# A change to a kernel

A Trainium2 kernel in raw Bass. Each change is traced through the code before it is run; then its result is given, and at the end why.

## The inputs

From the reference program:

~~~python
kernel_name = 'mk_conv_preact_d2_conv_nchw8_r2_1a1ac5'
~~~

The reference program's inputs, by name, type and shape:

~~~text
x: float32 [2, 8, 256, 512]
L0_conv_Wq: float32 [8, 256, 256]
L0_conv_bq: float32 [8, 256]
L0_conv_q_conv_w: float32 [8, 8, 1, 7]
L0_conv_q_conv_b: float32 [8]
L0_conv_Wk: float32 [8, 256, 256]
L0_conv_bk: float32 [8, 256]
L0_conv_k_conv_w: float32 [8, 8, 1, 7]
L0_conv_k_conv_b: float32 [8]
L0_conv_Wv: float32 [8, 256, 256]
L0_conv_bv: float32 [8, 256]
L0_conv_v_conv_w: float32 [8, 8, 1, 7]
L0_conv_v_conv_b: float32 [8]
L0_conv_Wo: float32 [8, 256, 256]
L0_conv_bo: float32 [8, 256]
L0_conv_o_conv_w: float32 [8, 8, 1, 1]
L0_conv_o_conv_b: float32 [8]
L1_conv_weight: float32 [8, 8, 3, 3]
L1_conv_bias: float32 [8]
~~~

## The kernel

This version passes the check below. Parts that the changes do not touch are left out, as marked.

~~~python
import math
from contextlib import ExitStack
import numpy as np
import concourse.bass as bass
from concourse import mybir
FP32 = mybir.dt.float32
BF16 = mybir.dt.bfloat16
ALU = mybir.AluOpType
ACT = mybir.ActivationFunctionType
AX = mybir.AxisListType
B, C, F, W = 2, 8, 256, 512
P = 128
HEADS = 8
DH = F // HEADS
GROUPS = 4
CPG = C // GROUPS
FH = F // P
QKV = 3 * F
# ... lines 19 to 23 left out
WIN_UNROLL = 4
WPAD = WINDOWS * OW
YROWS = WPAD + 2 * PAD
KR = P // C
OR = KR - 3
# ... lines 29 to 53 left out
        used = [(h, at, k) for h in range(h0, h0 + n) for at, k in taps[h].items()]
        r0 = min(min(at[0] for _, at, _ in used), F - KR)
        assert max(at[0] for _, at, _ in used) < r0 + KR
# ... lines 57 to 71 left out
ENTRIES = SPHERE_SIDE.shape[1] // OR
CHUNK = 36
CHUNKS = -(-ENTRIES // CHUNK)
# ... lines 75 to 77 left out
    for i, (h0, n, r0, shifts, _) in enumerate(SPHERE_BLOCKS):
# ... lines 79 to 98 left out
def constants():
    cos, sin = rope_tables()
    part = np.arange(P)
# ... lines 102 to 111 left out
def allocators(nc, ctx):
    def sb(name, shape, dt=FP32):
        return ctx.enter_context(nc.sbuf_tensor(name, shape, dt))
    def ps(name, shape):
        return ctx.enter_context(nc.psum_tensor(name, shape, FP32))
# ... lines 117 to 125 stand in the diff
        GT = CPG * FH
        x = sb("p_x", [P, B * C * FH, W])
        xh = sb("p_xh", [P, B * C * FH, W], BF16)
        xl = sb("p_xl", [P, B * C * FH, W], BF16)
        stats = sb("p_stats", [P, B * GROUPS, GT * 6])
# ... lines 131 to 144 left out
        bias = [sb(f"p_bias{s}", [P, 2, QKV // 2]) for s in range(2)]
        WT = W // P
        y = [sb(f"p_y{s}", [P, 2, QKV // 2]) for s in range(WT)]
        acc = [ps(f"p_acc{s}", [P, 2, 512]) for s in range(WT)]
# ... lines 149 to 153 left out
        ones_set = sem("p_ones_set")
# ... lines 155 to 161 left out
        normed = sem("p_normed")
        x_hi = sem("p_x_hi")
        x_lo = sem("p_x_lo")
        acc_full = [sem(f"p_acc_full{s}") for s in range(2)]
        y_ready = [sem(f"p_y_ready{s}") for s in range(WT)]
        y_out = [sem(f"p_y_out{s}") for s in range(WT)]
        ORDER = [(b, g) for g in range(GROUPS) for b in range(B)]
# ... lines 169 to 175 stand in the diff
                             T["x"][b, g * CPG:(g + 1) * CPG].rearrange("c (f p) w -> p (c f) w", p=P)).then_inc(x_in[k], 16)
            sp.wait_ge(zero_set, 1)
# ... lines 178 to 193 left out
        def _(act):
# ... lines 195 to 204 left out
            def high_part(i, cc):
                act.wait_ge(w_in[cc], 16 * (i + 1))
                act.wait_ge(acc_full[cc], 1 + i * B * WT)
                nc.scalar.activation(wh[cc][:], w[cc][:], ACT.Copy).then_inc(wh_done, 1)
# ... lines 209 to 219 left out
        def _(pool):
            nc.gpsimd.memset(ones[:], 1.0 / P).then_inc(ones_set, 1)
            nc.gpsimd.memset(zero[:], 0.0).then_inc(zero_set, 1)
            with pool.Fori(0, C // 2) as i:
                for cc in range(2):
                    pool.wait_ge(wh_done, 2 * i + cc + 1)
# ... lines 226 to 232 stand in the diff
                for t in range(GT):
                    nc.vector.bn_stats(stats[:, b * GROUPS + g, 6 * t:6 * t + 6], x[:, t0 + t, :]).then_inc(tile_stats, 1)
# ... lines 235 to 259 left out
            with v.Fori(0, C // 2) as i:
                for cc in range(2):
                    v.wait_ge(bias_in[cc], 16 * (i + 1))
                    for b in range(B):
                        for t in range(WT):
                            n = (i * 2 + cc) * B + b
                            v.wait_ge(acc_full[cc], 1 + (i * B + b) * WT + t + 1)
                            v.wait_ge(y_out[t], 1 + 16 * n)
# ... lines 268 to 274 stand in the diff
            nc.tensor.matmul(acc[WT - 1][:, 0, B * GROUPS:2 * B * GROUPS], ones[:], mv[:, :, 1], start=True, stop=False).then_inc(stat_sums, 1)
            pe.wait_ge(group_stats, B * GROUPS + 2)
            nc.tensor.matmul(acc[WT - 1][:, 0, B * GROUPS:2 * B * GROUPS], ones[:], dev2[:], start=False, stop=True).then_inc(stat_sums, 1)
# ... lines 278 to 296 left out
def convolve(nc, T, Y, QK, V):
    with ExitStack() as ctx:
        sb, ps, sem = allocators(nc, ctx)
        KF = 2 * FH
# ... lines 301 to 308 left out
        turned = [sb(f"c_turned{s}", [P, KF, W]) for s in range(2)]
# ... lines 310 to 316 left out
        acc_full = [sem(f"c_acc_full{s}") for s in range(WIN_UNROLL)]
        qk_read = [sem(f"c_qk_read{s}") for s in range(WIN_UNROLL)]
        v_read = [sem(f"c_v_read{s}") for s in range(WIN_UNROLL)]
        v_stored = [sem(f"c_v_stored{s}") for s in range(WIN_UNROLL)]
# ... lines 321 to 330 left out
        block = ctx.enter_context(nc.Block())
        @block.sync
        def _(sp):
# ... lines 334 to 344 left out
            for b in range(B):
                with sp.Fori(0, WINDOWS // WIN_UNROLL) as i:
                    for s in range(WIN_UNROLL):
                        sp.wait_ge(acc_full[s], 1 + b * TURNS + i)
                        sp.dma_start(win[s][:], Y[b, bass.ds((i * WIN_UNROLL + s) * OW, KW)].rearrange("w c f -> (w c) f")
# ... lines 350 to 356 stand in the diff
                    for s in range(WIN_UNROLL):
                        pe.wait_ge(win_in[s], 16 * (b * TURNS + i + 1))
                        pe.wait_ge(qk_read[s], 1 + b * TURNS + i)
                        pe.wait_ge(v_read[s], 1 + b * TURNS + i)
                        for kf in range(KF):
                            nc.tensor.matmul(acc_qk[s][:, kf * C * OW:(kf + 1) * C * OW], win[s][:, kf * P:(kf + 1) * P],
                                             band[:, kf // FH, :], start=True, stop=True)
                        nc.tensor.matmul(acc_v[s][0:C * OW, 0:F], band[:, 2, :], win[s][:, 2 * F:3 * F],
# ... lines 365 to 371 stand in the diff
                    v.wait_ge(lo_done, b * C)
                with v.Fori(0, WINDOWS // WIN_UNROLL) as i:
# ... lines 374 to 396 left out
        def _(pool):
            for b in range(B):
                for o in range(C):
                    n = b * C + o
                    tab = [t[:].rearrange("p k (a w) -> p k a w", a=1).broadcast_to([P, 2, FH, W]) for t in (cos, sin)]
                    pool.wait_ge(turn_done, n + 1)
                    mine = qk[:, :, o, 0:W].rearrange("p (k f) w -> p k f w", k=2)
                    nc.gpsimd.tensor_tensor(mine, mine, tab[0], ALU.mult).then_inc(cos_done, 1)
                    other = turned[n % 2][:].rearrange("p (k f) w -> p k f w", k=2)
# ... lines 406 to 412 stand in the diff
                    for s in range(WIN_UNROLL):
                        act.wait_ge(acc_full[s], 1 + b * TURNS + i + 1)
                        act.wait_ge(v_stored[s], 1 + 16 * (b * TURNS + i))
# ... lines 416 to 433 left out
                act.wait_ge(lo_stored[s], 16 * B * C // 2)
def attend(nc, T, QK, V, Z):
# ... lines 436 to 624 stand in the diff
        NB = F // KR
        U = 4
        wmix = sb("r_wmix", [P, P])
        bmix = sb("r_bmix", [P, 1])
# ... lines 629 to 631 left out
        x1 = [sb(f"r_x1{s}", [P, W]) for s in range(U)]
        stats = sb("r_stats", [P, B, NB, 6])
# ... lines 634 to 636 left out
        acc = [ps(f"r_acc{s}", [P, W]) for s in range(U)]
        sums = ps("r_sums", [P, 2, B])
        consts_in = sem("r_consts_in")
# ... lines 640 to 648 stand in the diff
        dve = sem("r_dve")
        std_ready = sem("r_std_ready")
        s_stored = sem("r_s_stored")
# ... lines 652 to 657 stand in the diff
            for r in range(KR):
                sp.dma_start(wmix[r * C:(r + 1) * C, r * C:(r + 1) * C], T["w_mix"]).then_inc(consts_in, 16)
                sp.dma_start(bmix[r * C:(r + 1) * C], T["b_mix"]).then_inc(consts_in, 16)
            sp.dma_start(group[:], T["same_group"]).then_inc(consts_in, 16)
            for b in range(B):
# ... lines 663 to 671 stand in the diff
        def _(pool):
# ... lines 673 to 686 stand in the diff
            pe.wait_ge(dve, 3)
# ... lines 688 to 707 stand in the diff
            nc.vector.tensor_copy(small[:, 0, :], sums[:, 0, :]).then_inc(dve, 1)
            nc.vector.tensor_tensor(small[:, 1, :], mv[:, :, 0], sums[:, 0, :], ALU.subtract).then_inc(dve, 1)
# ... lines 710 to 714 left out
            nc.vector.reciprocal(out[:, :, 0], small[:, 5, :]).then_inc(dve, 1)
            v.wait_ge(dve, 5)
# ... lines 717 to 728 stand in the diff
            act.wait_ge(dve, 4)
            nc.scalar.activation(small[:, 5, :], small[:, 4, :], ACT.Sqrt).then_inc(std_ready, 1)
            act.wait_ge(dve, 6)
# ... lines 732 to 738 stand in the diff
        M = OR * C
        side = sb("s_side", [P, CHUNKS * CHUNK * OR])
        centre = sb("s_centre", [P, CHUNKS * CHUNK * OR])
# ... lines 742 to 746 left out
        mat_h = sb("s_mat_h", [P, CHUNKS * CHUNK, M], BF16)
        mat_l = sb("s_mat_l", [P, CHUNKS * CHUNK, M], BF16)
        bias = sb("s_bias", [M, 1])
        norm = sb("s_norm", [P, B, 2])
        raw = [sb(f"s_raw{s}", [P, XROW]) for s in range(B)]
        xn = [sb(f"s_xn{s}", [P, XROW]) for s in range(B)]
# ... lines 753 to 766 stand in the diff
        xh_done = [sem(f"s_xh_done{s}") for s in range(B)]
        xl_done = [sem(f"s_xl_done{s}") for s in range(B)]
# ... lines 769 to 774 stand in the diff
        block = ctx.enter_context(nc.Block())
        def blocks(engine):
            for first, count in SPHERE_RUNS:
# ... lines 778 to 787 left out
        def _(sp):
# ... lines 789 to 799 left out
            for at, h0, n, r0, shifts, e0 in blocks(sp):
                c0, cols = span(shifts)
# ... lines 802 to 809 left out
        def _(pool):
            for at, h0, n, r0, shifts, e0 in blocks(pool):
                for b in range(B):
                    pool.wait_ge(y_ready[b], at + 1)
                    pool.dma_start(out[b, :, bass.ds(h0, n)].rearrange("c h w -> h c w"),
                                   y[b][0:n * C]).then_inc(y_stored[b], 16)
            for b in range(B):
                pool.wait_ge(y_stored[b], 16 * BLOCKS)
        @block.scalar
        def _(act):
# ... lines 820 to 828 stand in the diff
                    act.wait_ge(raw_in[b], 16 * (at + 1))
                    act.wait_ge(xl_done[b], at)
                    nc.scalar.activation(xn[b][:, 0:cols], raw[b][:, 0:cols], ACT.Identity, bias=norm[:, b, 1:2],
                                         scale=norm[:, b, 0:1]).then_inc(xn_done[b], 1)
                    act.wait_ge(xn_done[b], at + 1)
                    act.wait_ge(acc_full[b], at)
# ... lines 835 to 841 stand in the diff
                    nc.vector.tensor_tensor(l_[0:k, o, :].rearrange("p (s c) -> p s c", c=C),
                                            w_[0:k, o, :].unsqueeze(1).broadcast_to([k, KR, C]),
# ... lines 844 to 853 stand in the diff
                    v.wait_ge(xh_done[b], at + 1)
                    nc.vector.tensor_tensor(xl[b][:, 0:cols], xn[b][:, 0:cols], xh[b][:, 0:cols], ALU.subtract).then_inc(xl_done[b], 1)
                for b in range(B):
# ... lines 857 to 859 left out
                    nc.vector.scalar_tensor_tensor(y[b][0:n * C], acc[b][0:n * C, :], bias[0:n * C], res[b][0:n * C],
                                                   ALU.add, ALU.add).then_inc(y_ready[b], 1)
        @block.tensor
        def _(pe):
# ... lines 864 to 876 stand in the diff
                    pe.wait_ge(y_ready[b], at)
                    for j, s in enumerate(shifts):
                        c0 = s - min(shifts)
# ... lines 880 to 883 left out
                        last = nc.tensor.matmul(acc[b][0:M, :], lo, xh[b][:, c0:c0 + W], start=False, stop=j == len(shifts) - 1)
                    last.then_inc(acc_full[b], 1)
def program(nc, T, out):
    def dram(name, shape, dt=FP32):
        return nc.dram_tensor(name, shape, dt).ap()
    Y = dram("Y", (B, YROWS, C, QKV))
    QK = dram("QK", (B, C, 2, 2, F, W), BF16)
    V = dram("V", (B, C, WPAD, F))
    Z = dram("Z", (B, F, C, W))
    X1 = dram("X1", (B, F, C, XROW))
    S = dram("S", (P, B, 2))
# ... lines 895 to 921 left out
    T, ins = {}, {}
# ... lines 923 to 925 left out
        T[name] = nc.dram_tensor("in_" + name, v.shape, mybir.dt.from_np(v.dtype), kind="ExternalInput").ap()
# ... lines 927 to 929 left out
~~~

## The check

Each version is built for the chip and then run in the instruction-level simulator with its race detector on. The run must end, and the outputs must be finite and agree with the reference within bounds. A version can fail by a data race, a semaphore race, a deadlock, NaN or inf, wrong values, a read of memory that it has not written, or a refusal by the build. The simulator fills memory that was never written with NaN and refuses most reads of bytes that still belong to an earlier tile.

## Change 1, to the kernel above

~~~diff
--- before.py
+++ after.py
@@ -117,9 +117,11 @@
     def sem(name):
         return ctx.enter_context(nc.semaphore(name))
     return sb, ps, sem
-def primed(engine, sems):
+def used(n):
+    return not isinstance(n, int) or n > 0
+def primed(engine, sems, n):
     for s in sems:
-        engine.sem_inc(s, 1)
+        engine.sem_inc(s, n)
 def project(nc, T, Y):
     with ExitStack() as ctx:
         sb, ps, sem = allocators(nc, ctx)
@@ -169,7 +171,7 @@
         block = ctx.enter_context(nc.Block())
         @block.sync
         def _(sp):
-            primed(sp, y_out)
+            primed(sp, y_out, 1)
             for k, (b, g) in enumerate(ORDER):
                 t0 = (b * C + g * CPG) * FH
                 sp.dma_start(x[:, t0:t0 + GT, :],
@@ -226,7 +228,7 @@
                     nc.gpsimd.tensor_tensor(wl[cc][:], w[cc][:], wh[cc][:], ALU.subtract).then_inc(w_split, 1)
         @block.vector
         def _(v):
-            primed(v, y_ready)
+            primed(v, y_ready, 1)
             for k, (b, g) in enumerate(ORDER):
                 t0 = (b * C + g * CPG) * FH
                 v.wait_ge(x_in[k], 16)
@@ -268,7 +270,7 @@
                             nc.vector.tensor_tensor(y[t][:], acc[t][:, :, 0:QKV // 2], bias[cc][:], ALU.add).then_inc(y_ready[t], 1)
         @block.tensor
         def _(pe):
-            primed(pe, acc_full)
+            primed(pe, acc_full, 1)
             pe.wait_ge(ones_set, 1)
             pe.wait_ge(group_stats, B * GROUPS)
             nc.tensor.matmul(acc[WT - 1][:, 0, 0:B * GROUPS], ones[:], mv[:, :, 0], start=True, stop=True)
@@ -350,7 +352,7 @@
                                      ).then_inc(win_in[s], 16)
         @block.tensor
         def _(pe):
-            primed(pe, acc_full)
+            primed(pe, acc_full, 1)
             pe.wait_ge(consts_in, 16 * NCONST)
             for b in range(B):
                 with pe.Fori(0, WINDOWS // WIN_UNROLL) as i:
@@ -365,7 +367,7 @@
                                          start=True, stop=True).then_inc(acc_full[s], 1)
         @block.vector
         def _(v):
-            primed(v, qk_read)
+            primed(v, qk_read, 1)
             v.wait_ge(consts_in, 16 * NCONST)
             for b in range(B):
                 if b:
@@ -406,7 +408,7 @@
                     nc.gpsimd.tensor_tensor(other, other, tab[1], ALU.mult).then_inc(sin_done, 1)
         @block.scalar
         def _(act):
-            primed(act, v_read + v_stored)
+            primed(act, v_read + v_stored, 1)
             act.wait_ge(consts_in, 16 * NCONST)
             for b in range(B):
                 with act.Fori(0, WINDOWS // WIN_UNROLL) as i:
@@ -436,189 +438,290 @@
     with ExitStack() as ctx:
         sb, ps, sem = allocators(nc, ctx)
         QT = W // P
-        PB = 4
-        HB = B * HEADS
-        STEPS = HB * QT
+        STEPS = HEADS * QT
+        CHANNELS = 2
+        UNITS = B * CHANNELS
+        ITERATIONS = C // CHANNELS
+        DV = DH + 1
+        KROWS = 3 * DH
+        SHIFTED = KROWS + 2
+        PROBS = 2
+        PARTS = 4
         ident = sb("a_ident", [P, P])
-        q = [sb(f"a_q{s}", [P, HEADS, W], BF16) for s in range(B)]
-        k = [sb(f"a_k{s}", [P, HEADS, W], BF16) for s in range(B)]
-        v = [sb(f"a_v{s}", [P, QT, F]) for s in range(B)]
-        wo = sb("a_wo", [P, FH, F])
-        bo = sb("a_bo", [P, FH])
-        negmax = sb("a_negmax", [P, 2 * QT])
-        total = sb("a_total", [P, 2 * QT])
-        inverse = sb("a_inverse", [P, 2 * QT])
-        prob = [sb(f"a_prob{s}", [P, W]) for s in range(PB)]
-        probT = [sb(f"a_probT{s}", [P, QT, W]) for s in range(2)]
-        o = [sb(f"a_o{s}", [P, QT, F]) for s in range(B)]
+        ident16 = sb("a_ident16", [P, P], BF16)
+        o = [sb(f"a_o{s}", [P, QT, F]) for s in range(2)]
+        q = [sb(f"a_q{u}", [SHIFTED, HEADS, W], BF16) for u in range(UNITS)]
+        k = [sb(f"a_k{u}", [SHIFTED, HEADS, W], BF16) for u in range(UNITS)]
+        v = [sb(f"a_v{s}", [P, QT, F]) for s in range(2)]
+        vp = [sb(f"a_vp{s}", [P, QT * HEADS, DV + DH], BF16) for s in range(2)]
+        wo = [sb(f"a_wo{s}", [P, FH, F]) for s in range(CHANNELS)]
+        bo = [sb(f"a_bo{s}", [P, FH]) for s in range(CHANNELS)]
+        negmax = [sb(f"a_negmax{u}", [P, STEPS]) for u in range(UNITS)]
+        maxparts = [sb(f"a_maxparts{u}", [P, 2 * HEADS, QT], BF16) for u in range(UNITS)]
+        maxrows = [sb(f"a_maxrows{u}", [2 * HEADS, W], BF16) for u in range(UNITS)]
+        prob = [sb(f"a_prob{s}", [P, QT, W]) for s in range(PROBS)]
+        ph = [sb(f"a_ph{s}", [P, QT, W], BF16) for s in range(PARTS)]
+        pl = [sb(f"a_pl{s}", [P, QT, W], BF16) for s in range(PARTS)]
+        inverse = [sb(f"a_inverse{s}", [P, QT]) for s in range(2)]
         oT = sb("a_oT", [P, FH, W])
         z = [sb(f"a_z{s}", [P, W]) for s in range(FH)]
-        score = [ps(f"a_score{s}", [P, W]) for s in range(PB)]
-        turn = [ps(f"a_turn{s}", [P, QT, P]) for s in range(2)]
-        mix = ps("a_mix", [P, 2, QT, DH])
+        row = [ps(f"a_row{s}", [P, W]) for s in range(2)]
+        col = [ps(f"a_col{s}", [P, W]) for s in range(2)]
+        mix = [ps(f"a_mix{s}", [P, QT, DV]) for s in range(2)]
+        turned = ps("a_turned", [2 * HEADS, W])
         out = ps("a_out", [P, W])
         const_in = sem("a_const_in")
-        qk_in = [sem(f"a_qk_in{s}") for s in range(B)]
-        v_in = [sem(f"a_v_in{s}") for s in range(B)]
-        wo_in = sem("a_wo_in")
-        score_full = sem("a_score_full")
+        ident16_set = sem("a_ident16_set")
+        ones_set = sem("a_ones_set")
+        qk_in = [sem(f"a_qk_in{u}") for u in range(UNITS)]
+        max_in = [sem(f"a_max_in{u}") for u in range(UNITS)]
+        v_in = [sem(f"a_v_in{s}") for s in range(2)]
+        wo_in = [sem(f"a_wo_in{s}") for s in range(CHANNELS)]
+        v_hi = sem("a_v_hi")
+        v_lo = sem("a_v_lo")
+        row_full = sem("a_row_full")
         max_done = sem("a_max_done")
+        max_hi = sem("a_max_hi")
+        max_split = sem("a_max_split")
+        max_turned = sem("a_max_turned")
+        max_kept = sem("a_max_kept")
+        col_full = sem("a_col_full")
         exp_done = sem("a_exp_done")
-        turned = sem("a_turned")
-        kept = [sem(f"a_kept{s}") for s in range(2)]
+        hi_act = sem("a_hi_act")
+        hi_dve = sem("a_hi_dve")
+        lo_dve = sem("a_lo_dve")
+        lo_pool = sem("a_lo_pool")
         mixed = sem("a_mixed")
         inverted = sem("a_inverted")
-        normed = [sem(f"a_normed{s}") for s in range(B)]
-        out_full = [sem(f"a_out_full{s}") for s in range(B)]
-        out_kept = [sem(f"a_out_kept{s}") for s in range(B)]
+        normed = sem("a_normed")
+        out_full = sem("a_out_full")
+        out_kept = sem("a_out_kept")
         z_stored = [sem(f"a_z_stored{s}") for s in range(FH)]
-        QK_LOADS = 8
-        TURN_LAG = 3
-        MIX_AT = {QT * (hh + 1) + 1: hh for hh in range(HB)}
-        TAIL_AT = {QT * HEADS * (s + 1) + 5 + 2 * j: (s, j) for s in range(B) for j in range(4)}
-        LAST = STEPS + TURN_LAG + 16
+        QK_LOADS = 6
+        HI_ACT, LO_DVE, LO_POOL = 3, 1, 3
+        SPLIT = STEPS
+        EXP = STEPS + 7
+        MIX = EXP + 2 * QT + 1
+        NORM = MIX + QT
+        TAIL = NORM + (HEADS - 1) * QT + 3
+        BODY = UNITS * STEPS
+        assert TAIL + 2 * 2 * FH + 2 < BODY
+        def pipeline(engine, ops):
+            at = [[f for p, f in ops if p == t] for t in range(2 * BODY)]
+            for t in range(BODY):
+                for f in at[t]:
+                    f(0)
+            with engine.Fori(0, ITERATIONS - 1) as i:
+                for t in range(BODY):
+                    for f in at[BODY + t]:
+                        f(i)
+                    for f in at[t]:
+                        f(i + 1)
+            for t in range(BODY, 2 * BODY):
+                for f in at[t]:
+                    f(ITERATIONS - 1)
+        def steps(first, emit, kinds=range(QT)):
+            return [(STEPS * u + first + t, lambda i, u=u, t=t: emit(i, u, t // QT, t % QT))
+                    for u in range(UNITS) for t in range(STEPS) if t % QT in kinds]
+        def heads(first, emit):
+            return [(STEPS * u + first + QT * h, lambda i, u=u, h=h: emit(i, u, h)) for u in range(UNITS) for h in range(HEADS)]
+        def units(first, emit):
+            return [(STEPS * u + first, lambda i, u=u: emit(i, u)) for u in range(UNITS)]
+        def tails(first, emit, kinds=range(2 * FH)):
+            return [(STEPS * u + first + 2 * j, lambda i, u=u, j=j: emit(i, u, j)) for u in range(UNITS) for j in kinds]
         block = ctx.enter_context(nc.Block())
         @block.sync
         def _(sp):
             sp.dma_start(ident[:], T["ident"]).then_inc(const_in, 16)
-            with sp.Fori(0, C) as i:
-                for s in range(B):
-                    sp.wait_ge(normed[s], 1 + i * HEADS)
-                    src = QK[s, bass.ds(i, 1)].rearrange("a p k f w -> (a p) k f w")
-                    for r in range(2):
-                        for part in range(2):
-                            row = (2 * r + part) * DH
-                            sp.dma_start(q[s][row:row + DH], src[part, 0].rearrange("(h d) w -> d h w", d=DH)).then_inc(qk_in[s], 16)
-                            row = (2 * part + r) * DH
-                            sp.dma_start(k[s][row:row + DH], src[part, 1].rearrange("(h d) w -> d h w", d=DH)).then_inc(qk_in[s], 16)
-                    sp.dma_start(v[s][:], V[s, bass.ds(i, 1), 0:W].rearrange("a (t p) f -> p (a t) f", p=P)).then_inc(v_in[s], 16)
-                    if s == 0:
-                        sp.wait_ge(out_kept[1], 1 + 4 * i)
-                        sp.dma_start(wo[:], T["w_o"][bass.ds(i, 1)].rearrange("a (h p) f -> p (a h) f", p=P)).then_inc(wo_in, 16)
-                        sp.dma_start(bo[:], T["b_o"][bass.ds(i, 1)].rearrange("a p h -> p (a h)")).then_inc(wo_in, 16)
+            def load(i):
+                for u in range(UNITS):
+                    s, c, unit = u % B, CHANNELS * i + u // B, UNITS * i + u
+                    if used(unit - UNITS + 1):
+                        sp.wait_ge(col_full, STEPS * (unit - UNITS + 1))
+                    src = QK[s, bass.ds(c, 1)].rearrange("a p k (h d) w -> p k (a d) h w", d=DH)
+                    for r, (qpart, kpart) in enumerate(((0, 0), (0, 1), (1, 0))):
+                        sp.dma_start(q[u][r * DH:(r + 1) * DH], src[qpart, 0]).then_inc(qk_in[u], 16)
+                        sp.dma_start(k[u][r * DH:(r + 1) * DH], src[kpart, 1]).then_inc(qk_in[u], 16)
+                    if used(unit - 1):
+                        sp.wait_ge(v_lo, unit - 1)
+                    sp.dma_start(v[u % 2][:], V[s, bass.ds(c, 1), 0:W].rearrange("a (t p) f -> p (a t) f", p=P)).then_inc(v_in[u % 2], 16)
+                    if s == B - 1:
+                        if used(unit - UNITS + 1):
+                            sp.wait_ge(out_kept, 2 * FH * (unit - UNITS + 1))
+                        sp.dma_start(wo[u // B][:], T["w_o"][bass.ds(c, 1)].rearrange("a (h p) f -> p (a h) f", p=P)).then_inc(wo_in[u // B], 16)
+                        sp.dma_start(bo[u // B][:], T["b_o"][bass.ds(c, 1)].rearrange("a p h -> p (a h)")).then_inc(wo_in[u // B], 16)
+            load(0)
+            with sp.Fori(1, ITERATIONS) as i:
+                load(i)
         @block.tensor
         def _(pe):
-            primed(pe, [mixed, turned])
             pe.wait_ge(const_in, 16)
-            def scores(i, t):
-                s, h, qt = t // (HEADS * QT), t // QT % HEADS, t % QT
-                if t % (HEADS * QT) == 0:
-                    pe.wait_ge(qk_in[s], 16 * QK_LOADS * (i + 1))
-                pe.wait_ge(exp_done, 1 + i * STEPS + max(t - PB + 1, 0))
-                nc.tensor.matmul(score[t % PB][:], q[s][:, h, qt * P:(qt + 1) * P], k[s][:, h, :],
-                                 start=True, stop=True).then_inc(score_full, 1)
-            def turn_probs(i, t):
-                pe.wait_ge(exp_done, 1 + i * STEPS + t + 1)
-                pe.wait_ge(kept[t % 2], 1 + i * (STEPS // 2) + t // 2)
+            pe.wait_ge(ident16_set, 1)
+            pe.wait_ge(ones_set, UNITS)
+            def row_scores(i, u, h, qt):
+                step = BODY * i + STEPS * u + QT * h + qt
+                if h == 0 and qt == 0:
+                    pe.wait_ge(qk_in[u], 16 * QK_LOADS * (i + 1))
+                if used(step - 1):
+                    pe.wait_ge(max_done, step - 1)
+                nc.tensor.matmul(row[qt % 2][:], q[u][0:KROWS, h, qt * P:(qt + 1) * P], k[u][0:KROWS, h, :],
+                                 start=True, stop=True).then_inc(row_full, 1)
+            def turn_max(i, u):
+                unit = UNITS * i + u
+                pe.wait_ge(max_split, unit + 1)
+                if used(unit):
+                    pe.wait_ge(max_kept, unit)
+                for qt in range(QT):
+                    last = nc.tensor.matmul(turned[:, qt * P:(qt + 1) * P], maxparts[u][:, :, qt], ident16[:], start=True, stop=True)
+                last.then_inc(max_turned, 1)
+            def col_scores(i, u, h, kt):
+                step = BODY * i + STEPS * u + QT * h + kt
+                if h == 0 and kt == 0:
+                    pe.wait_ge(max_in[u], 16 * (i + 1))
+                if used(step - 1):
+                    pe.wait_ge(exp_done, step - 1)
+                nc.tensor.matmul(col[kt % 2][:], k[u][:, h, kt * P:(kt + 1) * P], q[u][:, h, :],
+                                 start=True, stop=True).then_inc(col_full, 1)
+            def mix_step(i, u, h, qt):
+                head = HEADS * (UNITS * i + u) + h
+                if qt == 0:
+                    if h == 0:
+                        pe.wait_ge(v_lo, UNITS * i + u + 1)
+                    pe.wait_ge(lo_dve, LO_DVE * (head + 1))
+                    pe.wait_ge(lo_pool, LO_POOL * (head + 1))
+                    if used(head - 1):
+                        pe.wait_ge(normed, head - 1)
+                at = slice(qt * P, (qt + 1) * P)
                 for kt in range(QT):
-                    last = nc.tensor.transpose(turn[t % 2][:, kt, :], prob[t % PB][:, kt * P:(kt + 1) * P], ident[:])
-                last.then_inc(turned, 1)
-            def mix_head(i, hh):
-                s, h = hh // HEADS, hh % HEADS
-                if h == 0:
-                    pe.wait_ge(v_in[s], 16 * (i + 1))
-                for par in range(2):
-                    pe.wait_ge(kept[par], 1 + i * (STEPS // 2) + (hh + 1) * QT // 2)
-                if hh >= 2:
-                    pe.wait_ge(normed[(hh - 2) // HEADS], 1 + i * HEADS + (hh - 2) % HEADS + 1)
-                for qt in range(QT):
-                    for kt in range(QT):
-                        last = nc.tensor.matmul(mix[:, hh % 2, qt, :], probT[hh % 2][:, kt, qt * P:(qt + 1) * P],
-                                                v[s][:, kt, h * DH:(h + 1) * DH], start=kt == 0, stop=kt == QT - 1)
+                    vpart = vp[u % 2][:, kt * HEADS + h, :]
+                    nc.tensor.matmul(mix[h % 2][:, qt, :], ph[h % PARTS][:, kt, at], vpart[:, 0:DV], start=kt == 0, stop=False)
+                    nc.tensor.matmul(mix[h % 2][:, qt, 0:DH], ph[h % PARTS][:, kt, at], vpart[:, DV:], start=False, stop=False)
+                    last = nc.tensor.matmul(mix[h % 2][:, qt, :], pl[h % PARTS][:, kt, at], vpart[:, 0:DV],
+                                            start=False, stop=kt == QT - 1)
                 last.then_inc(mixed, 1)
-            def tail(i, s, j):
+            def tail(i, u, j):
+                unit = UNITS * i + u
                 if j == 0:
-                    pe.wait_ge(normed[s], 1 + (i + 1) * HEADS)
-                    pe.wait_ge(out_kept[1 - s], 1 + 4 * (i + s))
-                else:
-                    pe.wait_ge(out_kept[s], 1 + 4 * i + j)
+                    pe.wait_ge(normed, HEADS * (unit + 1))
+                if used(2 * FH * unit + j):
+                    pe.wait_ge(out_kept, 2 * FH * unit + j)
                 if j < FH:
                     for qt in range(QT):
-                        last = nc.tensor.transpose(out[:, qt * P:(qt + 1) * P], o[s][:, qt, j * P:(j + 1) * P], ident[:])
+                        last = nc.tensor.transpose(out[:, qt * P:(qt + 1) * P], o[u % 2][:, qt, j * P:(j + 1) * P], ident[:])
                 else:
                     fo = j - FH
-                    pe.wait_ge(wo_in, 32 * (i + 1))
+                    if fo == 0:
+                        pe.wait_ge(wo_in[u // B], 32 * (i + 1))
                     for fh in range(FH):
-                        last = nc.tensor.matmul(out[:], wo[:, fh, fo * P:(fo + 1) * P], oT[:, fh, :],
+                        last = nc.tensor.matmul(out[:], wo[u // B][:, fh, fo * P:(fo + 1) * P], oT[:, fh, :],
                                                 start=fh == 0, stop=fh == FH - 1)
-                last.then_inc(out_full[s], 1)
-            with pe.Fori(0, C) as i:
-                for t in range(LAST):
-                    if t < STEPS:
-                        scores(i, t)
-                    if 0 <= t - TURN_LAG < STEPS:
-                        turn_probs(i, t - TURN_LAG)
-                    if t - TURN_LAG in MIX_AT:
-                        mix_head(i, MIX_AT[t - TURN_LAG])
-                    if t - TURN_LAG in TAIL_AT:
-                        tail(i, *TAIL_AT[t - TURN_LAG])
-        def keep(engine, copy, i, t):
-            engine.wait_ge(turned, 1 + i * STEPS + t + 1)
-            hh, qt = t // QT, t % QT
-            if qt < 2:
-                engine.wait_ge(mixed, 1 + i * HB + max(hh - 1, 0))
-            copy(probT[hh % 2][:, :, qt * P:(qt + 1) * P], turn[t % 2][:]).then_inc(kept[t % 2], 1)
+                last.then_inc(out_full, 1)
+            pipeline(pe, steps(0, row_scores) + units(SPLIT + 1, turn_max) + steps(EXP, col_scores) + steps(MIX, mix_step)
+                     + tails(TAIL, tail))
         @block.vector
         def _(ve):
-            primed(ve, normed + kept[1:] + [inverted])
-            def norm_head(i, hh):
-                s, h, c0 = hh // HEADS, hh % HEADS, hh % 2 * QT
-                ve.wait_ge(exp_done, 1 + i * STEPS + (hh + 1) * QT)
-                nc.vector.reciprocal(inverse[:, c0:c0 + QT], total[:, c0:c0 + QT]).then_inc(inverted, 1)
-                ve.wait_ge(inverted, 1 + i * HB + hh + 1)
-                ve.wait_ge(mixed, 1 + i * HB + hh + 1)
-                if h == 0:
-                    ve.wait_ge(out_kept[s], 1 + 4 * i)
-                nc.vector.tensor_tensor(o[s][:, :, h * DH:(h + 1) * DH], mix[:, hh % 2],
-                                        inverse[:, c0:c0 + QT].unsqueeze(2).broadcast_to([P, QT, DH]),
-                                        ALU.mult).then_inc(normed[s], 1)
-            with ve.Fori(0, C) as i:
-                for t in range(LAST):
-                    if t < STEPS:
-                        ve.wait_ge(score_full, i * STEPS + t + 1)
-                        nc.vector.reduce_max(negmax[:, t % (2 * QT):t % (2 * QT) + 1], score[t % PB][:], AX.X,
-                                             negate=True).then_inc(max_done, 1)
-                    if 0 <= t - TURN_LAG < STEPS and (t - TURN_LAG) % 2:
-                        keep(ve, nc.vector.tensor_copy, i, t - TURN_LAG)
-                    if t - TURN_LAG - 1 in MIX_AT:
-                        norm_head(i, MIX_AT[t - TURN_LAG - 1])
+            ve.wait_ge(const_in, 16)
+            nc.vector.tensor_copy(ident16[:], ident[:]).then_inc(ident16_set, 1)
+            for u in range(UNITS):
+                nc.vector.memset(k[u][KROWS:SHIFTED], 1.0).then_inc(ones_set, 1)
+            for s in range(2):
+                nc.vector.memset(vp[s][:, :, DH:DV], 1.0).then_inc(ones_set, 1)
+            def row_max(i, u, h, qt):
+                step = BODY * i + STEPS * u + QT * h + qt
+                ve.wait_ge(row_full, step + 1)
+                nc.vector.reduce_max(negmax[u][:, QT * h + qt:QT * h + qt + 1], row[qt % 2][:], AX.X, negate=True).then_inc(max_done, 1)
+            def split_max(i, u):
+                unit = UNITS * i + u
+                high, low = (maxparts[u][:, n * HEADS:(n + 1) * HEADS, :].rearrange("p h t -> p (h t)") for n in range(2))
+                ve.wait_ge(max_done, STEPS * (unit + 1))
+                nc.vector.tensor_copy(high, negmax[u][:]).then_inc(max_hi, 1)
+                ve.wait_ge(max_hi, unit + 1)
+                nc.vector.tensor_tensor(low, negmax[u][:], high, ALU.subtract).then_inc(max_split, 1)
+            def high_part(i, u, h, kt):
+                head = HEADS * (UNITS * i + u) + h
+                ve.wait_ge(exp_done, QT * head + kt + 1)
+                nc.vector.tensor_copy(ph[h % PARTS][:, kt, :], prob[h % PROBS][:, kt, :]).then_inc(hi_dve, 1)
+            def low_part(i, u, h, kt):
+                head = HEADS * (UNITS * i + u) + h
+                ve.wait_ge(hi_act, HI_ACT * head + kt + 1)
+                nc.vector.tensor_tensor(pl[h % PARTS][:, kt, :], prob[h % PROBS][:, kt, :], ph[h % PARTS][:, kt, :],
+                                        ALU.subtract).then_inc(lo_dve, 1)
+            def invert(i, u, h):
+                ve.wait_ge(mixed, QT * (HEADS * (UNITS * i + u) + h + 1))
+                nc.vector.reciprocal(inverse[h % 2][:].unsqueeze(2), mix[h % 2][:, :, DH:DV]).then_inc(inverted, 1)
+            def norm(i, u, h):
+                unit, head = UNITS * i + u, HEADS * (UNITS * i + u) + h
+                if h == 0 and used(unit - 1):
+                    ve.wait_ge(out_full, 2 * FH * (unit - 2) + FH)
+                ve.wait_ge(inverted, head + 1)
+                nc.vector.tensor_tensor(o[u % 2][:, :, h * DH:(h + 1) * DH], mix[h % 2][:, :, 0:DH],
+                                        inverse[h % 2][:].unsqueeze(2).broadcast_to([P, QT, DH]), ALU.mult).then_inc(normed, 1)
+            pipeline(ve, steps(0, row_max) + units(SPLIT, split_max) + steps(EXP + 1, high_part, kinds=(3,))
+                     + steps(EXP + 2, low_part, kinds=(0,)) + heads(NORM, invert) + heads(NORM + 1, norm))
         @block.scalar
         def _(act):
-            primed(act, out_kept + z_stored + kept[:1] + [exp_done])
-            def keep_out(i, s, j):
-                act.wait_ge(out_full[s], 4 * i + j + 1)
+            act.wait_ge(ones_set, UNITS + 2)
+            def v_high(i, u):
+                unit = UNITS * i + u
+                act.wait_ge(v_in[u % 2], 16 * (UNITS // 2 * i + u // 2 + 1))
+                if used(unit - 1):
+                    act.wait_ge(mixed, STEPS * (unit - 1))
+                nc.scalar.activation(vp[u % 2][:, :, 0:DH], v[u % 2][:].rearrange("p t (h d) -> p (t h) d", d=DH), ACT.Copy).then_inc(v_hi, 1)
+            def keep_max(i, u):
+                unit = UNITS * i + u
+                act.wait_ge(max_turned, unit + 1)
+                nc.scalar.activation(maxrows[u][:], turned[:], ACT.Copy).then_inc(max_kept, 1)
+            def load_max(i, u):
+                act.wait_ge(max_kept, UNITS * i + u + 1)
+                act.dma_start(q[u][KROWS:SHIFTED], maxrows[u][:]).then_inc(max_in[u], 16)
+            def exp(i, u, h, kt):
+                head = HEADS * (UNITS * i + u) + h
+                if kt == 0:
+                    if used(head - PROBS + 1):
+                        act.wait_ge(lo_dve, LO_DVE * (head - PROBS + 1))
+                        act.wait_ge(lo_pool, LO_POOL * (head - PROBS + 1))
+                    if used(head - PARTS + 1):
+                        act.wait_ge(mixed, QT * (head - PARTS + 1))
+                act.wait_ge(col_full, QT * head + kt + 1)
+                nc.scalar.activation(prob[h % PROBS][:, kt, :], col[kt % 2][:], ACT.Exp).then_inc(exp_done, 1)
+            def high_part(i, u, h, kt):
+                head = HEADS * (UNITS * i + u) + h
+                act.wait_ge(exp_done, QT * head + kt + 1)
+                nc.scalar.activation(ph[h % PARTS][:, kt, :], prob[h % PROBS][:, kt, :], ACT.Copy).then_inc(hi_act, 1)
+            def keep_out(i, u, j):
+                unit = UNITS * i + u
+                act.wait_ge(out_full, 2 * FH * unit + j + 1)
                 if j < FH:
-                    nc.scalar.activation(oT[:, j, :], out[:], ACT.Copy).then_inc(out_kept[s], 1)
+                    nc.scalar.activation(oT[:, j, :], out[:], ACT.Copy).then_inc(out_kept, 1)
                 else:
-                    if j == FH:
-                        act.wait_ge(wo_in, 32 * (i + 1))
-                    act.wait_ge(z_stored[j - FH], 1 + 16 * (2 * i + s))
-                    nc.scalar.activation(z[j - FH][:], out[:], ACT.Identity, bias=bo[:, j - FH:j - FH + 1]).then_inc(out_kept[s], 1)
-            def store_z(i, s, j):
-                if j >= FH:
-                    fo = j - FH
-                    act.wait_ge(out_kept[s], 1 + 4 * i + j + 1)
-                    act.dma_start(Z[s, fo * P:(fo + 1) * P, bass.ds(i, 1)].rearrange("f a w -> f (a w)"),
-                                  z[fo][:]).then_inc(z_stored[fo], 16)
-            with act.Fori(0, C) as i:
-                for t in range(LAST):
-                    if t < STEPS:
-                        hh = t // QT
-                        act.wait_ge(max_done, i * STEPS + t + 1)
-                        act.wait_ge(turned, 1 + i * STEPS + max(t - PB + 1, 0))
-                        if t % QT == 0:
-                            act.wait_ge(inverted, 1 + i * HB + max(hh - 1, 0))
-                        nc.scalar.activation(prob[t % PB][:], score[t % PB][:], ACT.Exp,
-                                             bias=negmax[:, t % (2 * QT):t % (2 * QT) + 1],
-                                             accum_out=total[:, t % (2 * QT):t % (2 * QT) + 1]).then_inc(exp_done, 1)
-                    if 0 <= t - TURN_LAG < STEPS and (t - TURN_LAG) % 2 == 0:
-                        keep(act, lambda to, frm: nc.scalar.activation(to, frm, ACT.Copy), i, t - TURN_LAG)
-                    if t - TURN_LAG - 1 in TAIL_AT:
-                        keep_out(i, *TAIL_AT[t - TURN_LAG - 1])
-                    if t - TURN_LAG - 2 in TAIL_AT:
-                        store_z(i, *TAIL_AT[t - TURN_LAG - 2])
+                    if used(unit):
+                        act.wait_ge(z_stored[j - FH], 16 * unit)
+                    nc.scalar.activation(z[j - FH][:], out[:], ACT.Identity, bias=bo[u // B][:, j - FH:j - FH + 1]).then_inc(out_kept, 1)
+            def store_z(i, u, j):
+                unit, fo = UNITS * i + u, j - FH
+                act.wait_ge(out_kept, 2 * FH * unit + j + 1)
+                act.dma_start(Z[u % B, fo * P:(fo + 1) * P, bass.ds(CHANNELS * i + u // B, 1)].rearrange("f a w -> f (a w)"),
+                              z[fo][:]).then_inc(z_stored[fo], 16)
+            pipeline(act, units(SPLIT + 2, keep_max) + units(SPLIT + 3, load_max) + units(EXP - 2, v_high) + steps(EXP, exp)
+                     + steps(EXP + 1, high_part, kinds=(0, 1, 2))
+                     + tails(TAIL + 1, keep_out) + tails(TAIL + 2, store_z, kinds=range(FH, 2 * FH)))
             for fo in range(FH):
-                act.wait_ge(z_stored[fo], 1 + 16 * B * C)
+                act.wait_ge(z_stored[fo], 16 * B * C)
+        @block.gpsimd
+        def _(pool):
+            def v_low(i, u):
+                pool.wait_ge(v_hi, UNITS * i + u + 1)
+                nc.gpsimd.tensor_tensor(vp[u % 2][:, :, DV:], v[u % 2][:].rearrange("p t (h d) -> p (t h) d", d=DH),
+                                        vp[u % 2][:, :, 0:DH], ALU.subtract).then_inc(v_lo, 1)
+            def low_part(i, u, h, kt):
+                head = HEADS * (UNITS * i + u) + h
+                if kt < HI_ACT:
+                    pool.wait_ge(hi_act, HI_ACT * head + kt + 1)
+                else:
+                    pool.wait_ge(hi_dve, head + 1)
+                nc.gpsimd.tensor_tensor(pl[h % PARTS][:, kt, :], prob[h % PROBS][:, kt, :], ph[h % PARTS][:, kt, :],
+                                        ALU.subtract).then_inc(lo_pool, 1)
+            pipeline(pool, units(EXP - 1, v_low) + steps(EXP + 2, low_part, kinds=(1, 2, 3)))
 def residual(nc, T, Z, X1, S):
     with ExitStack() as ctx:
         sb, ps, sem = allocators(nc, ctx)
@@ -640,9 +743,9 @@
         wzero = sem("r_wzero")
         z_in = [sem(f"r_z_in{s}") for s in range(U)]
         x_in = [sem(f"r_x_in{s}") for s in range(U)]
-        acc_full = [sem(f"r_acc_full{s}") for s in range(U)]
-        x1_ready = [sem(f"r_x1_ready{s}") for s in range(U)]
-        stats_done = [sem(f"r_stats_done{s}") for s in range(U)]
+        acc_full = sem("r_acc_full")
+        x1_ready = sem("r_x1_ready")
+        stats_done = sem("r_stats_done")
         x1_stored = [sem(f"r_x1_stored{s}") for s in range(U)]
         aggregated = sem("r_aggregated")
         summed = sem("r_summed")
@@ -652,6 +755,8 @@
         NCONST = 2 * KR + 1
         STORES = 3
         block = ctx.enter_context(nc.Block())
+        def before(b, i, s):
+            return b * NB + i * U + s
         @block.sync
         def _(sp):
             sp.wait_ge(wzero, 1)
@@ -663,9 +768,9 @@
                 with sp.Fori(0, NB // U) as i:
                     for s in range(U):
                         rows = bass.ds((i * U + s) * KR, KR)
-                        sp.wait_ge(acc_full[s], 1 + b * (NB // U) + i)
+                        sp.wait_ge(acc_full, U + 1 + before(b, i, s) - U)
                         sp.dma_start(z[s][:], Z[b, rows].rearrange("h c w -> (h c) w")).then_inc(z_in[s], 16)
-                        sp.wait_ge(x1_ready[s], 1 + b * (NB // U) + i)
+                        sp.wait_ge(x1_ready, U + 1 + before(b, i, s) - U)
                         sp.dma_start(x[s][:],
                                      T["x"][b, :, rows].rearrange("c h w -> h c w")).then_inc(x_in[s], 16)
         @block.gpsimd
@@ -673,14 +778,14 @@
             nc.gpsimd.memset(wmix[:], 0.0).then_inc(wzero, 1)
         @block.tensor
         def _(pe):
-            primed(pe, acc_full)
+            primed(pe, [acc_full], U + 1)
             pe.wait_ge(consts_in, 16 * NCONST)
             for b in range(B):
                 with pe.Fori(0, NB // U) as i:
                     for s in range(U):
                         pe.wait_ge(z_in[s], 16 * (b * (NB // U) + i + 1))
-                        pe.wait_ge(x1_ready[s], 1 + b * (NB // U) + i)
-                        nc.tensor.matmul(acc[s][:], wmix[:], z[s][:], start=True, stop=True).then_inc(acc_full[s], 1)
+                        pe.wait_ge(x1_ready, U + 1 + before(b, i, s) - U)
+                        nc.tensor.matmul(acc[s][:], wmix[:], z[s][:], start=True, stop=True).then_inc(acc_full, 1)
             pe.wait_ge(aggregated, B)
             nc.tensor.matmul(sums[:, 0, :], group[:], mv[:, :, 0], start=True, stop=True)
             nc.tensor.matmul(sums[:, 1, :], group[:], mv[:, :, 1], start=True, stop=False).then_inc(summed, 1)
@@ -688,20 +793,19 @@
             nc.tensor.matmul(sums[:, 1, :], group[:], small[:, 2, :], start=False, stop=True).then_inc(summed, 1)
         @block.vector
         def _(v):
-            primed(v, x1_ready)
+            primed(v, [x1_ready], U + 1)
             v.wait_ge(consts_in, 16 * NCONST)
             for b in range(B):
                 with v.Fori(0, NB // U) as i:
                     for s in range(U):
                         turn = b * (NB // U) + i
-                        v.wait_ge(acc_full[s], 1 + turn + 1)
+                        v.wait_ge(acc_full, U + 1 + before(b, i, s) + 1)
                         v.wait_ge(x_in[s], 16 * (turn + 1))
-                        v.wait_ge(x1_stored[s], 1 + 16 * STORES * turn)
-                        nc.vector.scalar_tensor_tensor(x1[s][:], acc[s][:], bmix[:], x[s][:], ALU.add, ALU.add).then_inc(x1_ready[s], 1)
-                        v.wait_ge(x1_ready[s], 1 + turn + 1)
-                        nc.vector.bn_stats(stats[:, b, bass.ds(i * U + s, 1), :].rearrange("p a n -> p (a n)"), x1[s][:]).then_inc(stats_done[s], 1)
-            for s in range(U):
-                v.wait_ge(stats_done[s], B * NB // U)
+                        v.wait_ge(x1_stored[s], U + 1 + 16 * STORES * turn)
+                        nc.vector.scalar_tensor_tensor(x1[s][:], acc[s][:], bmix[:], x[s][:], ALU.add, ALU.add).then_inc(x1_ready, 1)
+                        v.wait_ge(x1_ready, U + 1 + before(b, i, s) + 1)
+                        nc.vector.bn_stats(stats[:, b, bass.ds(i * U + s, 1), :].rearrange("p a n -> p (a n)"), x1[s][:]).then_inc(stats_done, 1)
+            v.wait_ge(stats_done, B * NB)
             for b in range(B):
                 nc.vector.bn_aggr(mv[:, b, :], stats[:, b].rearrange("p n s -> p (n s)")).then_inc(aggregated, 1)
             v.wait_ge(summed, 1)
@@ -717,12 +821,12 @@
             nc.vector.scalar_tensor_tensor(out[:, :, 1], small[:, 0, :], -1.0, out[:, :, 0], ALU.mult, ALU.mult).then_inc(dve, 1)
         @block.scalar
         def _(act):
-            primed(act, x1_stored)
+            primed(act, x1_stored, U + 1)
             for b in range(B):
                 with act.Fori(0, NB // U) as i:
                     for s in range(U):
                         rows = bass.ds((i * U + s) * KR, KR)
-                        act.wait_ge(x1_ready[s], 1 + b * (NB // U) + i + 1)
+                        act.wait_ge(x1_ready, U + 1 + before(b, i, s) + 1)
                         for to, frm, n in ((PAD_L, 0, W), (0, W - PAD_L, PAD_L), (PAD_L + W, 0, PAD_R)):
                             act.dma_start(X1[b, rows, :, to:to + n].rearrange("h c w -> (h c) w"),
                                           x1[s][:, frm:frm + n]).then_inc(x1_stored[s], 16)
@@ -732,7 +836,7 @@
             act.dma_start(S, out[:]).then_inc(s_stored, 16)
             act.wait_ge(s_stored, 16)
             for s in range(U):
-                act.wait_ge(x1_stored[s], 1 + 16 * STORES * B * NB // U)
+                act.wait_ge(x1_stored[s], U + 1 + 16 * STORES * B * NB // U)
 def sphere(nc, T, X1, S, out):
     with ExitStack() as ctx:
         sb, ps, sem = allocators(nc, ctx)
@@ -753,14 +857,14 @@
         xh = [sb(f"s_xh{s}", [P, XROW], BF16) for s in range(B)]
         xl = [sb(f"s_xl{s}", [P, XROW], BF16) for s in range(B)]
         res = [sb(f"s_res{s}", [M, W]) for s in range(B)]
-        y = [sb(f"s_y{s}", [M, W]) for s in range(B)]
+        y = [sb(f"s_y{s}", [P, W]) for s in range(B)]
         made = [ps(f"s_made{s}", [P, CHUNK * OR]) for s in range(4)]
         acc = [ps(f"s_acc{s}", [P, W]) for s in range(B)]
         consts_in = sem("s_consts_in")
         l_ready = sem("s_l_ready")
-        made_full = [sem(f"s_made_full{s}") for s in range(4)]
-        mat_hi = [sem(f"s_mat_hi{s}") for s in range(4)]
-        mat_lo = [sem(f"s_mat_lo{s}") for s in range(4)]
+        made_full = sem("s_made_full")
+        mat_hi = sem("s_mat_hi")
+        mat_lo = sem("s_mat_lo")
         raw_in = [sem(f"s_raw_in{s}") for s in range(B)]
         res_in = [sem(f"s_res_in{s}") for s in range(B)]
         xn_done = [sem(f"s_xn_done{s}") for s in range(B)]
@@ -769,6 +873,7 @@
         acc_full = [sem(f"s_acc_full{s}") for s in range(B)]
         y_ready = [sem(f"s_y_ready{s}") for s in range(B)]
         y_stored = [sem(f"s_y_stored{s}") for s in range(B)]
+        MADE = 4
         KS = 2 * 3 * KR
         KC = 3 * KR
         NCONST = 3 + 9 + OR + 1
@@ -820,9 +925,9 @@
             act.wait_ge(consts_in, 16 * NCONST)
             with act.Fori(0, CHUNKS) as i:
                 for o in range(C):
-                    act.wait_ge(made_full[o % 4], i * (C // 4) + o // 4 + 1)
+                    act.wait_ge(made_full, i * C + o + 1)
                     nc.scalar.activation(mat_h[:, bass.ds(i * CHUNK, CHUNK), o::C].rearrange("p e h -> p (e h)"),
-                                         made[o % 4][:], ACT.Copy).then_inc(mat_hi[o % 4], 1)
+                                         made[o % 4][:], ACT.Copy).then_inc(mat_hi, 1)
             for at, h0, n, r0, shifts, e0 in blocks(act):
                 c0, cols = span(shifts)
                 for b in range(B):
@@ -835,7 +940,7 @@
                     nc.scalar.activation(xh[b][:, 0:cols], xn[b][:, 0:cols], ACT.Copy).then_inc(xh_done[b], 1)
         @block.vector
         def _(v):
-            primed(v, mat_lo)
+            primed(v, [mat_lo], MADE + 1)
             v.wait_ge(consts_in, 16 * NCONST)
             for o in range(C):
                 for k, w_, l_ in ((KS, w_side, l_side), (KC, w_centre, l_centre)):
@@ -844,10 +949,10 @@
                                             slot[0:k].unsqueeze(2).broadcast_to([k, KR, C]), ALU.mult).then_inc(l_ready, 1)
             with v.Fori(0, CHUNKS) as i:
                 for o in range(C):
-                    v.wait_ge(mat_hi[o % 4], i * (C // 4) + o // 4 + 1)
+                    v.wait_ge(mat_hi, i * C + o + 1)
                     at = bass.ds(i * CHUNK, CHUNK)
                     nc.vector.tensor_tensor(mat_l[:, at, o::C].rearrange("p e h -> p (e h)"), made[o % 4][:],
-                                            mat_h[:, at, o::C].rearrange("p e h -> p (e h)"), ALU.subtract).then_inc(mat_lo[o % 4], 1)
+                                            mat_h[:, at, o::C].rearrange("p e h -> p (e h)"), ALU.subtract).then_inc(mat_lo, 1)
             for at, h0, n, r0, shifts, e0 in blocks(v):
                 c0, cols = span(shifts)
                 for b in range(B):
@@ -864,13 +969,12 @@
             pe.wait_ge(l_ready, 2 * C)
             with pe.Fori(0, CHUNKS) as i:
                 for o in range(C):
-                    pe.wait_ge(mat_lo[o % 4], 1 + i * (C // 4) + o // 4)
+                    pe.wait_ge(mat_lo, MADE + 1 + i * C + o - MADE)
                     cols = bass.ds(i * (CHUNK * OR), CHUNK * OR)
                     nc.tensor.matmul(made[o % 4][:], l_side[0:KS, o, :], side[0:KS, cols], start=True, stop=False)
                     nc.tensor.matmul(made[o % 4][:], l_centre[0:KC, o, :], centre[0:KC, cols],
-                                     start=False, stop=True).then_inc(made_full[o % 4], 1)
-            for s in range(4):
-                pe.wait_ge(mat_lo[s], 1 + CHUNKS * C // 4)
+                                     start=False, stop=True).then_inc(made_full, 1)
+            pe.wait_ge(mat_lo, MADE + 1 + CHUNKS * C)
             for at, h0, n, r0, shifts, e0 in blocks(pe):
                 for b in range(B):
                     pe.wait_ge(xl_done[b], at + 1)
~~~

### Trace

Step 1, the hunks.
- Helpers: `used(n)`, and `primed(engine, sems, n)` adding `n`. The callers in `project` and `convolve` pass 1.
- `attend`: rewritten. Four units per iteration; buffers q, k, v, vp, prob, ph, pl; PSUM row, col, mix, turned, out.
- `residual`: `acc_full`, `x1_ready`, `stats_done` become single semaphores; primes are `U + 1`; `before(b, i, s)`; waits rewritten. Touches z, x, x1, acc.
- `sphere`: y widened to P rows; `made_full`, `mat_hi`, `mat_lo` merged; prime `MADE + 1`. Touches the four `made` banks.

Step 2, primes of 1. The old body was `sem_inc(s, 1)`, so `n = 1` gives the same value in both earlier phases.

Step 3, space in `attend`. PSUM: row 2, col 2, mix 2 (4*33*4 = 528 bytes), turned 1, out 1, which is 8 banks. SBUF per partition: q and k 32768 each, o 8192, v 8192, vp 8320, wo 4096, maxrows 4096, prob, ph and pl 16384 each, oT and z 8192 together, plus about 2 KB. That is near 158 KB, far below 208 KB.

Step 4, score operands. KROWS = 96, SHIFTED = 98. `memset(k[u][KROWS:SHIFTED], 1.0)` writes rows 96 and 97 of k. Rows 96 and 97 of q come from `maxrows` (16 rows, high heads then low heads), in the order of the [2, HEADS, W] destination. Is q read before they land? `pe.wait_ge(max_in[u], 16 * (i + 1))` precedes the first `col_scores`, while `row_scores` reads only 0:96. PE waits for four ones increments, and the k memsets are the first four on the Vector queue. The two vp memsets are covered by Scalar's wait for `UNITS + 2`, then v_hi, v_lo.

Step 5, slot reuse in `attend`. Row step 2 waits `max_done >= 1`, so step 0 has been reduced. Col step 2 waits `exp_done >= 1`. Head 2 in mix waits `normed >= 1`. Head 2 in prob waits `lo_dve >= 1` and `lo_pool >= 3`; head 4 in ph waits `mixed >= 4`. Unit 4 loads q[0] after `col_full >= 32`, unit 0's 32 col steps. Unit 2 loads v[0] after `v_lo >= 1`. Unit 5 loads wo[0] after `out_kept >= 8`, units 0 and 1. Norm of unit 2 waits `out_full >= 2`, unit 0's two transposes. Each "done" count includes the last user of the slot.

Step 6, accumulation and the pipeline. Each qt group in a mix bank starts at kt 0 and finishes before the next start, so a later `first_mm` clears bits of closed groups only. Positions: EXP 39, MIX 48, NORM 52, TAIL 83; last position 83 + 96 + 8 = 187, below 256. Can the sp queue stall the ring? Unit 5's wo load needs unit 1's tail, near position 123, while unit 6 is needed from 192. v for unit 4 needs unit 2's v_lo, near 102. No cycle appears.

Step 7, `residual` counts. U = 4, and `primed(pe, [acc_full], U + 1)` starts acc_full at 5. After d matmuls it is 5 + d. The Vector wait `U + 1 + before(b, i, s) + 1` is 6 + n, that is, matmuls 0..n done: consistent with base 5. Priming of x1_stored at 5 with waits of 5 + 48 * turn is also consistent.

Step 8, does the sp wait protect z[s]? It is `sp.wait_ge(acc_full, U + 1 + before(b, i, s) - U)`, which is n + 1. Item n reuses the slot of item n - 4, so matmuls 0..n-4 must be done: d >= n - 3, value n + 2. The wait gives only d >= n - 4.
- n = 0: waits 1, no predecessor.
- n = 3: waits 4, no predecessor.
- n = 4: waits 5, met by the prime alone, d = 0. z[0] may be overwritten before matmul 0.
- A middle n = 20: waits 21, d >= 16, only items 0..15, while z[0] is held by item 16.
- The last n of a full run has the same gap of one.

The old wait `1 + turn` against a prime of 1 demanded `turn` matmuls on that slot, which included n - 4.

Step 9, does another wait close it? On sp before item 4 stand `x1_ready` waits of 1 to 4, all met by that prime of 5. No wait on z_in occurs on sp. PE cannot start matmul 0 until z_in[0] reaches 16 and all 33 constants land; sp issues the item 4 load without regard to either. So the two DMAs into z[0] are unordered writes, and the second is unordered with matmul 0's read. Nothing in queue order helps: the Trainium skill's DMA page, "Two DMAs through the same engine are not ordered", says completion of one is guaranteed only by its semaphore. Their increments also share z_in[0], so `pe.wait_ge(z_in[s], 16)` can be met by a mixture; that is a secondary symptom of the same gap.

Step 10, the siblings. `sp.wait_ge(x1_ready, ...)` has the same value, so x[0] is reloaded unguarded. `pe.wait_ge(x1_ready, ...)` lets matmul 4 into acc[0] with x1_ready at 5, before the Vector read of item 0. x1[s] itself is guarded by x1_stored.

Step 11, `sphere`. mat_lo starts at 5; PE waits `MADE + 1 + i * C + o - MADE`. At i = 0, o = 4 that is 5, already met, so `made[0]` may be rewritten while the high copy or the subtraction of o = 0 reads it. The same missing one, on a PSUM bank. The final wait `MADE + 1 + CHUNKS * C` is right. The y widening changes only allocation; writers and the store still use 0:n*C.

Step 12, weighing. `attend` closes in the printed lines. The first fault met is in `residual`: the second-turn loads of z[0] and x[0] have no order with the first turn's load and readers on any schedule. The semaphore mixing follows from the same pair of DMAs, while the overlapping writes exist as soon as the second one is issued. The forecast is a data race, with a semaphore race as the closest alternative label.

Verdict before the run: it fails with a data race (chance of passing: 4 in 100).

### Result

The version failed with a data race.

~~~text
RaceCondition: Single-core race (core 0)
WRITE(r_z0) without proper synchronization with prior op READ(r_z0) which is PE instruction #8716, but this WRITE is only synchronized with PE instructions through #8715. The current op is SDMA packets on HWDGE queue of SP (qSPDynamicHW) engines 0,1,2,3,4,5,6,7,8,9,10,11,12,13,14,15 (#375 on engine 0).
Prior Instruction I-11686 :  PE Matmult wait:S[r_x1_ready]>=R[PE_tmp_11683] out=[dt.float32@r_acc0_set:[[512, 128], [1, 512]]] in=[dt.float32@r_z0_set:[[512, 128], [1, 512]], dt.float32@r_wmix_set:[[128, 128], [1, 128]]] start_tensor_calc=True stop_tensor_calc=True tile_size=(128, 128) tile_position=(0, 0)  update:S[r_acc_full]++1
Current Instruction I-11512 :  SP DMACopy out=[dt.float32@r_z0_set:[[512, 128], [1, 512]], R64[SP_bcreg0_lo:SP_bcreg0_hi]] in=[dt.float32@Z_set:R[SP_tmp_11510][[512, 128], [1, 512]], R64[SP_bcreg0_lo:SP_bcreg0_hi]] queue=qSPDynamicHW mode=Copy oob_is_err=True cce_op=AluOpType.bypass single_packet=False ant_dge_precooked=True  update:S[r_z_in0]+=16
~~~

## Trying a fix

Step 8 found this: I-11512 is the SP reload of `r_z0`, PE #8716 (I-11686) the matmul still reading it; synchronisation ends at #8715, one short. The reuse wait needs one more; so do the waits of steps 10 and 11.

~~~diff
--- before.py
+++ after.py
@@ -769,7 +769,7 @@
                     for s in range(U):
                         rows = bass.ds((i * U + s) * KR, KR)
-                        sp.wait_ge(acc_full, U + 1 + before(b, i, s) - U)
+                        sp.wait_ge(acc_full, U + 1 + before(b, i, s) - U + 1)
                         sp.dma_start(z[s][:], Z[b, rows].rearrange("h c w -> (h c) w")).then_inc(z_in[s], 16)
-                        sp.wait_ge(x1_ready, U + 1 + before(b, i, s) - U)
+                        sp.wait_ge(x1_ready, U + 1 + before(b, i, s) - U + 1)
                         sp.dma_start(x[s][:],
                                      T["x"][b, :, rows].rearrange("c h w -> h c w")).then_inc(x_in[s], 16)
@@ -785,5 +785,5 @@
                     for s in range(U):
                         pe.wait_ge(z_in[s], 16 * (b * (NB // U) + i + 1))
-                        pe.wait_ge(x1_ready, U + 1 + before(b, i, s) - U)
+                        pe.wait_ge(x1_ready, U + 1 + before(b, i, s) - U + 1)
                         nc.tensor.matmul(acc[s][:], wmix[:], z[s][:], start=True, stop=True).then_inc(acc_full, 1)
             pe.wait_ge(aggregated, B)
@@ -970,5 +970,5 @@
             with pe.Fori(0, CHUNKS) as i:
                 for o in range(C):
-                    pe.wait_ge(mat_lo, MADE + 1 + i * C + o - MADE)
+                    pe.wait_ge(mat_lo, MADE + 1 + i * C + o - MADE + 1)
                     cols = bass.ds(i * (CHUNK * OR), CHUNK * OR)
                     nc.tensor.matmul(made[o % 4][:], l_side[0:KS, o, :], side[0:KS, cols], start=True, stop=False)
~~~

Item n now waits for n + 2: items 0 to 3 ask for 2 to 5, met by the prime of 5, and item 4 asks for 6, which counts item 0's completion. No wait asks for an item later than n - 4, so no cycle arises. The four `made` banks follow the same arithmetic. The remaining risk is a fault in `sphere`, or wrong values from `attend`, that the race hid; the printed lines show neither. Chance of passing: 90 in 100.

The patched version passed the check.

The run confirms that the four raised waits pass the check; on a chip the patched version was not run. The patch cures the fault: each reuse wait now counts item n - 4 and no later one. It gives up no part of the change. "No wait asks for an item later than n - 4" holds only for these waits; `v.wait_ge(acc_full, U + 1 + before(b, i, s) + 1)` asks for item n. No hunk was run alone.

## Why change 1 failed

Where nothing else orders a slot's reuse, some wait before it must count the increment of the slot's last user, or one that is ordered after it; here that is arithmetic on the code's own counts. Before the change a prime of 1 with `1 + b * (NB // U) + i`, on a semaphore per slot, included the slot's last matmul. A chip can be harmed: nothing else holds the load back. The Trainium skill's DMA page says that DMA engines do not wait on semaphores, so only a wait on the issuing queue can hold it.

The trace in hindsight. The forecast was right. Step 8 decided it: it set the wait value n + 1 against the n + 2 needed, with item 4 passing on the prime alone, and the message confirms that gap for `z[0]`. Step 9's unordered pair of loads and mixed counts on `z_in[0]` follow from the code, but the message names only the load against the matmul's read. The gaps of step 10 (`x[0]`, `acc[0]`) and step 11 (`made[0]`) stand in the failing code and were not run to a message; the patched version closes them by raising those waits by one.

To carry over. When per-slot semaphores are merged into one primed counter, subtract the prime from the wait for item n. Where each item adds one, in item order, and no other wait orders the reuse, check that the remainder is at least n - slots + 1. Do this for each slot-reuse wait, since waits for finished items can be exact while slot-reuse waits are one short.
